# A change to a kernel

A Trainium2 kernel in raw Bass. Each change is traced through the code before it is run; then its result is given, and at the end why.

## The inputs

The reference program's inputs, by name, type and shape:

~~~text
L0_attn_x: float32 [8, 1024, 128]
L0_attn_A_log: float32 [128, 16]
L0_attn_D_param: float32 [128]
L0_attn_Wd: float32 [128, 128]
L0_attn_bd: float32 [128]
L0_attn_WB: float32 [128, 16]
L0_attn_bB: float32 [16]
L0_attn_WC: float32 [128, 16]
L0_attn_bC: float32 [16]
L0_attn_Wr: float32 [128, 4]
L0_attn_br: float32 [4]
L0_attn_up_w: float32 [4, 128, 512]
L0_attn_up_b: float32 [4, 512]
L0_attn_down_w: float32 [4, 512, 128]
L0_attn_down_b: float32 [4, 128]
L0_attn_ln_w: float32 [128]
L0_attn_ln_b: float32 [128]
L0_ffn_w_gate: int32 [384, 128]
L0_ffn_w_up: int32 [384, 128]
L0_ffn_w_down: int32 [128, 384]
~~~

## The kernel

This version passes the check below. Parts that the changes do not touch are left out, as marked.

~~~python
from contextlib import ExitStack
import numpy as np
import concourse.bass as bass
from concourse import mybir
F32 = mybir.dt.float32
F32R = mybir.dt.float32r
BF16 = mybir.dt.bfloat16
I32 = mybir.dt.int32
ALU = mybir.AluOpType
ACT = mybir.ActivationFunctionType
X = mybir.AxisListType.X
NB, L, D = 8, 1024, 128
S = 16
E, F = 4, 512
NF = F // 128
H = 384
NH = H // 128
HALF = 512
NJ = HALF // 128
EPS = 1e-5
INV127 = 1.0 / 127.0
CLIP_B, CLIP_H = 2.0, 100.0
SAFE_B, SAFE_H = 1.98, 90.0
NDECAY = 8
NPROD = 4
FIRST_FULL, LAST_FULL = 3, 6
Y_GROUPS = [(0, 3), (3, 6), (6, 8)]
DE = D + E
PE_STEPS = [
    (0, "B", "y_turn"), (1, "C", "x_turn", 0), (2, "B", "up", 0), (3, "B", "up", 1), (4, "C", "ff_up", 0),
    (5, "B", "down", 0), (7, "C", "ff_down", 0), (8, "B", "up", 2), (9, "B", "down", 1), (10, "P", "z"),
    (11, "P", "bc"), (12, "B", "up", 3), (13, "B", "down", 2), (14, "C", "x_turn", 1), (15, "B", "up", 4),
    (16, "B", "down", 3), (17, "C", "ff_up", 1), (18, "B", "up", 5), (19, "P", "b_turn"), (20, "B", "down", 4),
    (22, "B", "up", 6), (23, "C", "ff_down", 1), (25, "B", "down", 5), (26, "P", "b_spread", 0),
    (27, "P", "b_spread", 1), (27, "B", "up", 7), (28, "B", "down", 6), (30, "B", "down", 7), (31, "P", "flag"),
]
ACT_STEPS = [
    (0, "B", "y_copy"), (1, "B", "router_exp"), (2, "C", "x_high", 0), (2, "B", "silu", 0), (3, "B", "silu", 1),
    (4, "C", "gate", 0), (6, "A", "decay", 1), (8, "B", "silu", 2), (10, "P", "z_copy"), (11, "P", "bc_copy"),
    (12, "B", "silu", 3), (13, "A", "decay", 2), (13, "P", "softplus"), (13, "P", "bc_mid"), (14, "C", "x_high", 1),
    (15, "B", "silu", 4), (17, "C", "gate", 1), (18, "B", "silu", 5), (19, "A", "decay", 3), (22, "B", "silu", 6),
    (23, "P", "x_scaled"), (27, "B", "silu", 7), (28, "P", "decay_bound"), (28, "P", "decay", 0),
]
DVE_STEPS = [
    (1, "B", "router_shift"), (2, "C", "x_low", 0), (2, "C", "stats", 1, 0), (3, "B", "router_pick"),
    (4, "C", "norm", 1, 0), (5, "C", "ff_mul", 0), (7, "B", "weigh", 0), (8, "C", "ff_sum", 0),
    (9, "C", "stats", 1, 1), (10, "C", "norm", 0, 2), (11, "B", "weigh", 1), (12, "C", "norm", 1, 1),
    (14, "B", "weigh", 2), (15, "C", "x_low", 1), (16, "P", "bc_low"), (17, "B", "weigh", 3), (18, "C", "ff_mul", 1),
    (19, "B", "stats", 0, 0), (20, "P", "b_max"), (20, "P", "delta"), (21, "B", "weigh", 4), (22, "B", "norm", 0, 0),
    (24, "C", "ff_sum", 1), (26, "B", "stats", 0, 1), (26, "B", "weigh", 5), (27, "C", "norm", 1, 2),
    (27, "P", "bound", 0), (28, "P", "bound", 1), (28, "B", "norm", 0, 1), (29, "B", "weigh", 6),
    (30, "P", "majorant"), (31, "P", "flag"), (31, "B", "weigh", 7),
]
POOL_STEPS = [
    (3, "C", "rstd", 1, 0), (5, "C", "affine", 1), (8, "B", "mix", 0), (9, "C", "rstd", 0, 2), (10, "C", "rstd", 1, 1),
    (12, "B", "mix", 1), (12, "P", "bc_rest"), (15, "B", "mix", 2), (18, "B", "mix", 3), (20, "B", "rstd", 0, 0),
    (22, "B", "mix", 4), (23, "B", "affine", 0), (25, "C", "rstd", 1, 2), (27, "B", "rstd", 0, 1),
    (27, "B", "mix", 5), (28, "P", "bound_input"), (30, "B", "mix", 6), (31, "B", "mix", 7),
]
FILLS = {
    "z": ["U0", "U1"], "bc": ["U0", "U1"], "up": ["U0", "U1", "U0", "U1"], "ff_up": ["U0", "U1"] * NH,
    "down": ["D"], "ff_down": ["D"], "y_turn": ["T"] * len(Y_GROUPS), "x_turn": ["T"],
    "b_turn": ["T"], "b_spread": ["T"], "flag": ["T"],
}
class Iteration:
    def __init__(self, i):
        full = not isinstance(i, int)
        offset = {"P": 1, "A": 0, "B": -1, "C": -2}
        self.b, self.runs, self.ran = {}, {}, {}
        for stage, d in offset.items():
            self.b[stage] = i + d
            self.runs[stage] = full or 0 <= i + d < NB
            self.ran[stage] = i + d if full else min(max(i + d, 0), NB)
    def tasks(self, steps, step):
        return [t[1:] for t in steps if t[0] == step and self.runs[t[1]]]
    def fills(self, bank, stage, task, k=0):
        before, count = 0, None
        per = {"P": 0, "B": 0, "C": 0}
        for t in PE_STEPS:
            n = sum(x == bank for x in FILLS[t[2]])
            per[t[1]] += n
            if t[1:] == (stage, *task):
                count = before + k + 1
            if self.runs[t[1]]:
                before += n
        assert count is not None
        return sum(per[s] * self.ran[s] for s in per) + count
def ssm_moe_ffn_kernel(nc, xT, x, a_log, d_param, wd, bd, wbc, bbc, wr, br, up_w, up_b, down_w, down_b,
                       ln_w, ln_b, wg, wu, wdn, ident_c, sel_c, rev_c, out):
    ctx = ExitStack()
    with ctx:
        def sb(name, shape, dt=F32):
            return ctx.enter_context(nc.sbuf_tensor(name, shape, dt))
        def pb(name, shape, dt=F32):
            return ctx.enter_context(nc.psum_tensor(name, shape, dt))
        def sem(name):
            return ctx.enter_context(nc.semaphore(name))
# ... lines 98 to 101 left out
        wg_sb = sb("wg_sb", [D, H], F32R)
        wu_sb = sb("wu_sb", [D, H], F32R)
# ... lines 104 to 116 left out
        identb = sb("identb", [128, 128], BF16)
        selcol = sb("selcol", [128, 2 * S])
        sel = sb("sel", [128, 2 * S, 128], BF16)
# ... lines 120 to 140 left out
        delta = sb("delta", [D, L])
        dx = sb("dx", [D, L])
        x_again = sb("x_again", [D, L])
        decay = sb("decay", [D, NDECAY, L])
# ... lines 145 to 157 left out
        weighed = sb("weighed", [128, 2, NJ, D])
# ... lines 159 to 161 left out
        x1h = sb("x1h", [D, HALF], F32R)
        x1l = sb("x1l", [D, HALF], F32R)
        hh = sb("hh", [128, NH, HALF])
# ... lines 165 to 168 left out
        rstd = sb("rstd", [128, 2, NJ])
        psB = pb("psB", [D, L])
        psC = pb("psC", [D, L])
        bank = {n: pb("ps" + n, [128, HALF]) for n in ("U0", "U1", "D", "T")}
        filled = {n: sem(f"filled_{n}") for n in bank}
        drained = {n: sem(f"drained_{n}") for n in bank}
        consts_in = sem("consts_in")
# ... lines 176 to 190 left out
        x_scaled = sem("x_scaled")
# ... lines 192 to 195 left out
        dx_ready = sem("dx_ready")
# ... lines 197 to 200 left out
        state_ready = sem("state_ready")
# ... lines 202 to 206 left out
        router_exp = sem("router_exp")
# ... lines 208 to 212 left out
        x_high = [sem(f"x_high{c}") for c in range(2)]
        def wait(eng, s, value):
            if not isinstance(value, int) or value > 0:
                eng.wait_ge(s, value)
        def wait_apart(eng, s, value):
            eng.wait_ge(consts_in, 16)
            wait(eng, s, value)
        def iterate(eng, body):
            for i in range(-1, FIRST_FULL):
                body(Iteration(i))
            with eng.Fori(FIRST_FULL, LAST_FULL + 1) as i:
                body(Iteration(i))
            for i in range(LAST_FULL + 1, NB + 2):
                body(Iteration(i))
        def half(t, c):
            return t[:, c * HALF:(c + 1) * HALF]
        def by_token(n):
            return bank[n][:, :].rearrange("p (j d) -> p j d", j=NJ)
# ... lines 231 to 253 left out
            def body(it):
                if it.runs["P"]:
                    b = it.b["P"]
                    wait(sp_, x_scaled, 2 * b)
                    wait(sp_, dx_ready, b)
                    sp_.dma_start(xT_sb[:, :], xT[b]).then_inc(xT_in, 16)
                if it.runs["A"]:
                    b = it.b["A"]
                    wait(sp_, prod_ready, S * b)
                    wait(sp_, x_again_in, 16 * b)
                    sp_.dma_start(x_again[:, :], xT[b]).then_inc(x_again_in, 16)
                if it.runs["B"]:
                    b = it.b["B"]
                    for c in range(2):
                        wait(sp_, affine_steps[c], 3 * b)
                        sp_.dma_start(xt[:, c, :, :], x[b].rearrange("(c j p) d -> c p j d", p=128, c=2)[c]
                                      ).then_inc(xt_in[c], 16)
                if it.runs["C"]:
                    b = it.b["C"]
                    for c in range(2):
                        wait(sp_, normed[c], 3 * b + 3)
                        sp_.dma_start(out[b].rearrange("(c j p) d -> c p j d", p=128, c=2)[c], x2[:, c, :, :]
                                      ).then_inc(out_done[c], 16)
# ... lines 277 to 281 left out
        def _(pe):
            def scan_operand(it, s, which):
                b = it.b["A"]
                ps, ready, used = (psB, b_ready, inp_ready) if which == 0 else (psC, c_ready, prod_ready)
                wait(pe, used, S * b + s)
                if which == 0 and s == 0:
                    wait(pe, bc_parts_ready, b + 1)
                for c in range(2):
                    mm = pe.matmul(half(ps, c), sel[:, which * S + s, :], half(bc_parts, c), start=True, stop=True)
                mm.then_inc(ready, 1)
            def fill(it, name, stage, task, k=0):
                wait(pe, drained[name], it.fills(name, stage, task, k) - 1)
            def run(it, stage, name, *args):
                b = it.b[stage]
                task = (name, *args)
                banks = FILLS[name]
                if name in ("z", "bc"):
                    wait(pe, xT_in, 16 * (b + 1))
                    for c in range(2):
                        fill(it, banks[c], stage, task)
                        pe.matmul(bank[banks[c]][:, :], (wd_sb if name == "z" else wbc_sb)[:, :], half(xT_sb, c),
                                  start=True, stop=True).then_inc(filled[banks[c]], 1)
                if name == "b_turn":
                    wait_apart(pe, drained["U1"], it.fills("U1", "P", ("bc",)))
                    fill(it, "T", stage, task)
                    for j in range(2 * NJ):
                        mm = pe.transpose(bank["T"][:, j * 32:j * 32 + 32], bcf[0:32, j * 128:(j + 1) * 128],
                                          ident[0:32, 0:32])
                    mm.then_inc(filled["T"], 1)
                if name == "b_spread":
                    (c,) = args
# ... lines 313 to 319 left out
                if name == "flag":
                    wait(pe, flag_steps, 3 * b + 3)
                    fill(it, "T", stage, task)
                    pe.matmul(bank["T"][0:1, 0:3], ones_col[:, :], over[:, :], start=True, stop=True
                              ).then_inc(filled["T"], 1)
                if name == "y_turn":
                    wait(pe, added, S * (b + 1))
                    for n, (j0, j1) in enumerate(Y_GROUPS):
                        fill(it, "T", stage, task, n)
                        for j in range(j0, j1):
                            mm = pe.matmul(bank["T"][:, (j - j0) * DE:(j - j0 + 1) * DE],
                                           y[:, j * 128:(j + 1) * 128], ident_wr[:, :], start=True, stop=True)
                        mm.then_inc(filled["T"], 1)
                if name == "up":
                    c, e = divmod(args[0], E)
                    for f in range(NF):
                        fill(it, banks[f], stage, task, f // 2)
                        pe.matmul(bank[banks[f]][:, :], up_sb[:, e, f * 128:(f + 1) * 128], half(y, c),
                                  start=True, stop=True).then_inc(filled[banks[f]], 1)
                if name == "down":
                    k = args[0]
                    e = k % E
                    fill(it, "D", stage, task)
                    pe.matmul(bank["D"][:, :], sel[:, 0, :],
                              bias_down[:, e, :, :].rearrange("p j d -> p (j d)"), start=True, stop=False,
                              skip_group_check=True)
                    for u in ("U0", "U1"):
                        wait(pe, drained[u], it.fills(u, "B", ("up", k), 1))
                    for j in range(NJ):
                        for f in range(NF):
                            mm = pe.matmul(bank["D"][:, j * 128:(j + 1) * 128],
                                           hid[:, k % 2, f, j * 128:(j + 1) * 128], down_sb[:, e * NF + f, :],
                                           start=False, stop=(f == NF - 1), skip_group_check=True)
                    mm.then_inc(filled["D"], 1)
                if name == "x_turn":
                    (c,) = args
                    wait(pe, normed[c], 3 * b + 2)
                    fill(it, "T", stage, task)
                    for j in range(NJ):
                        mm = pe.transpose(bank["T"][:, j * 128:(j + 1) * 128], x1[:, c, j, :], ident)
                    mm.then_inc(filled["T"], 1)
                if name == "ff_up":
                    (c,) = args
                    wait(pe, drained["T"], it.fills("T", stage, ("x_turn", c)))
                    for m in range(NH):
                        for u, w in (("U0", wg_sb), ("U1", wu_sb)):
                            fill(it, u, stage, task, m)
                            pe.matmul(bank[u][:, :], w[:, m * 128:(m + 1) * 128], x1h[:, :], start=True, stop=False)
                            pe.matmul(bank[u][:, :], w[:, m * 128:(m + 1) * 128], x1l[:, :], start=False, stop=True
                                      ).then_inc(filled[u], 1)
                if name == "ff_down":
                    (c,) = args
                    wait(pe, drained["U1"], it.fills("U1", stage, ("ff_up", c), NH - 1))
                    fill(it, "D", stage, task)
                    for j in range(NJ):
# ... lines 375 to 379 left out
            def body(it):
                for s in range(S):
                    if it.runs["A"]:
                        if s == 0:
                            scan_operand(it, 0, 0)
                        scan_operand(it, s, 1)
                    for t in it.tasks(PE_STEPS, 2 * s):
                        run(it, *t)
                    if it.runs["A"] and s + 1 < S:
                        scan_operand(it, s + 1, 0)
                    for t in it.tasks(PE_STEPS, 2 * s + 1):
                        run(it, *t)
# ... lines 392 to 395 left out
        def _(act):
# ... lines 397 to 401 left out
            def run(it, stage, name, *args):
# ... lines 403 to 438 left out
                if name == "decay_bound":
                    act.wait_ge(delta_next, b + 1)
                    nc.scalar.activation(amx[:, :], next_delta[:, :], ACT.Exp, scale=a_max[:, 0:1]
                                         ).then_inc(amx_ready, 1)
                if name == "decay":
                    for s in range(4 * args[0], 4 * args[0] + 4):
                        if s == 0:
                            act.wait_ge(delta_next, b + 1)
                        wait(act, state_ready, S * b + s - NDECAY + 1)
                        nc.scalar.activation(decay[:, s % NDECAY, :], next_delta[:, :], ACT.Exp, scale=a_sb[:, s:s + 1]
                                             ).then_inc(decay_ready, 1)
                if name == "y_copy":
                    wait(act, mixed, 8 * b)
                    for n, (j0, j1) in enumerate(Y_GROUPS):
                        act.wait_ge(filled["T"], it.fills("T", "B", ("y_turn",), n))
                        nc.scalar.activation(ytok[:, j0:j1, :].rearrange("p j d -> p (j d)"),
                                             bank["T"][:, 0:(j1 - j0) * DE], ACT.Copy).then_inc(drained["T"], 1)
                if name == "router_exp":
                    act.wait_ge(router_steps, 9 * b + 3)
                    nc.scalar.activation(ex[:, :, :], rs[:, :, :], ACT.Exp).then_inc(router_exp, 1)
                if name == "silu":
                    k = args[0]
                    for f in range(NF):
                        u = FILLS["up"][f]
                        act.wait_ge(filled[u], it.fills(u, "B", ("up", k), f // 2))
                        nc.scalar.activation(hid[:, k % 2, f, :], bank[u][:, :], ACT.Silu,
                                             bias=upb_sb[:, (k % E) * NF + f:(k % E) * NF + f + 1]
                                             ).then_inc(drained[u], 1)
                if name == "x_high":
                    (c,) = args
                    act.wait_ge(filled["T"], it.fills("T", stage, ("x_turn", c)))
                    nc.scalar.activation(x1h[:, :], bank["T"][:, :], ACT.Copy).then_inc(x_high[c], 1)
                if name == "gate":
                    (c,) = args
                    for m in range(NH):
                        act.wait_ge(filled["U0"], it.fills("U0", stage, ("ff_up", c), m))
                        nc.scalar.activation(hh[:, m, :], bank["U0"][:, :], ACT.Silu, scale=INV127
                                             ).then_inc(drained["U0"], 1)
            def body(it):
                for step in range(2 * S):
                    for t in it.tasks(ACT_STEPS, step):
                        run(it, *t)
            iterate(act, body)
        @block.vector
        def _(dve):
            v = nc.vector
            steps = [0]
            def setup(ins):
                steps[0] += 1
                ins.then_inc(setup_dve, 1)
                dve.wait_ge(setup_dve, steps[0])
# ... lines 490 to 515 left out
            def wide(t, n, d):
                return t.rearrange("p (n o) -> p n o", o=1).to_broadcast([128, n, d])
            def fast_input(s):
                v.tensor_tensor(inp[:, :], dx[:, :], psB[:, :], ALU.mult).then_inc(inp_ready, 1)
            def slow_input(b, s):
                dve.wait_ge(x_again_in, 16 * (b + 1))
                v.tensor_tensor(inp[:, :], delta[:, :], psB[:, :], ALU.mult).then_inc(slow_steps, 1)
                dve.wait_ge(slow_steps, 1)
                v.tensor_scalar(inp[:, :], inp[:, :], CLIP_B, -CLIP_B, ALU.min, ALU.max).then_inc(slow_steps, 1)
                dve.wait_ge(slow_steps, 2)
                dve.sem_clear(slow_steps)
                v.tensor_tensor(inp[:, :], inp[:, :], x_again[:, :], ALU.mult).then_inc(inp_ready, 1)
            def slow_scan(s):
                a = decay[:, s % NDECAY, :]
                def step(now, before):
                    if before is None:
                        v.tensor_copy(state[:, now], inp[:, now]).then_inc(slow_steps, 1)
                    else:
                        v.scalar_tensor_tensor(out=state[:, now], in0=a[:, now], scalar=state[:, before],
                                               in1=inp[:, now], op0=ALU.mult, op1=ALU.add).then_inc(slow_steps, 1)
                    dve.wait_ge(slow_steps, 1)
                    v.tensor_scalar(state[:, now], state[:, now], CLIP_H, -CLIP_H, ALU.min, ALU.max
                                    ).then_inc(slow_steps, 1)
                    dve.wait_ge(slow_steps, 2)
                    dve.sem_clear(slow_steps)
                step(slice(0, 1), None)
                with dve.Fori(1, L) as t:
                    step(bass.ds(t, 1), bass.ds(t - 1, 1))
                v.tensor_copy(state[:, L - 1:L], state[:, L - 1:L]).then_inc(state_ready, 1)
            def run(it, stage, name, *args):
# ... lines 546 to 548 left out
                    v.tensor_reduce(bmax[:, :], bank["T"][:, 0:64 * NJ].rearrange("p (j s) -> p j s", s=32)[:, :, 0:S],
                                    X, ALU.max, apply_absolute_value=True).then_inc(drained["T"], 1)
# ... lines 551 to 559 left out
                if name == "bound":
# ... lines 561 to 564 left out
                    v.tensor_tensor_reduce(half(bnd, c), half(next_delta, c), bank["T"][:, :], 1.0, 0.0,
                                           ALU.mult, ALU.max, peak[:, c:c + 1]).then_inc(drained["T"], 1)
                if name == "majorant":
                    dve.wait_ge(amx_ready, b + 1)
                    dve.wait_ge(bnd_ready, 2 * (b + 1))
                    wait(dve, state_ready, S * b)
                    v.tensor_tensor_scan(inp[:, :], amx[:, :], bnd[:, :], 0.0, ALU.mult, ALU.add
                                         ).then_inc(flag_steps, 1)
                    dve.wait_ge(flag_steps, 3 * b + 1)
# ... lines 574 to 577 left out
                if name == "flag":
                    dve.wait_ge(filled["T"], it.fills("T", "P", ("flag",)))
                    v.tensor_reduce(clip_flag[:, :], bank["T"][0:1, 0:3], X, ALU.max).then_inc(drained["T"], 1)
                    dve.wait_ge(drained["T"], it.fills("T", "P", ("flag",)))
                if name == "router_shift":
                    dve.wait_ge(drained["T"], it.fills("T", "B", ("y_turn",), len(Y_GROUPS) - 1))
                    v.tensor_tensor(rs[:, :, :], ytok[:, :, D:DE],
                                    br_sb[:, :].rearrange("p (o e) -> p o e", o=1).to_broadcast([128, 2 * NJ, E]),
                                    ALU.add).then_inc(router_steps, 1)
# ... lines 587 to 607 left out
                if name == "weigh":
                    k = args[0]
                    c, e = divmod(k, E)
                    dve.wait_ge(filled["D"], it.fills("D", "B", ("down", k)))
                    dve.wait_ge(router_steps, 9 * (b + 1))
                    wait(dve, mixed, 8 * b + k - 1)
                    v.tensor_tensor(weighed[:, k % 2, :, :], by_token("D"),
                                    top_w[:, c * NJ:(c + 1) * NJ, e:e + 1].to_broadcast([128, NJ, D]), ALU.mult
                                    ).then_inc(drained["D"], 1)
                if name in ("stats", "ff_sum"):
                    c = args[0]
                    n = 2 if name == "ff_sum" else args[1]
# ... lines 620 to 628 left out
                        v.scalar_tensor_tensor(out=x2[:, c, :, :].rearrange("p j d -> p (j d)"), in0=bank["D"][:, :],
                                               scalar=INV127, in1=x1[:, c, :, :].rearrange("p j d -> p (j d)"),
                                               op0=ALU.mult, op1=ALU.add).then_inc(drained["D"], 1)
# ... lines 632 to 651 left out
                if name == "x_low":
                    (c,) = args
                    dve.wait_ge(x_high[c], b + 1)
                    v.tensor_tensor(x1l[:, :], bank["T"][:, :], x1h[:, :].bitcast(F32), ALU.subtract
                                    ).then_inc(drained["T"], 1)
                if name == "ff_mul":
                    (c,) = args
                    for m in range(NH):
                        dve.wait_ge(drained["U0"], it.fills("U0", stage, ("ff_up", c), m))
                        dve.wait_ge(filled["U1"], it.fills("U1", stage, ("ff_up", c), m))
                        v.scalar_tensor_tensor(out=hh[:, m, :], in0=bank["U1"][:, :], scalar=INV127, in1=hh[:, m, :],
                                               op0=ALU.mult, op1=ALU.mult).then_inc(drained["U1"], 1)
            def body(it):
                b = it.b["A"]
                if it.runs["A"]:
                    dve.wait_ge(parts_ready, b + 1)
                    v.tensor_copy(bc_parts[:, :], parts[:, :]).then_inc(bc_parts_ready, 1)
                    v.tensor_tensor(dx[:, :], next_delta[:, :], xT_sb[:, :], ALU.mult).then_inc(dx_ready, 1)
                    clips = dve.value_load(clip_flag[0:1, 0:1], min_val=0, max_val=128)
                    with dve.If(clips > 0):
                        v.tensor_copy(delta[:, :], next_delta[:, :]).then_inc(slow_steps, 1)
                        dve.wait_ge(slow_steps, 1)
                        dve.sem_clear(slow_steps)
                    with dve.Else():
                        dve.nop()
                    dve.nop()
                for s in range(S):
                    if it.runs["A"]:
                        if s == 0:
                            wait_apart(dve, dx_ready, b + 1)
                        with dve.If(clips > 0):
                            dve.wait_ge(b_ready, S * b + s + 1)
                            slow_input(b, s)
                            dve.wait_ge(decay_ready, S * b + s + 1)
                            dve.wait_ge(inp_ready, S * b + s + 1)
                            slow_scan(s)
                        with dve.Else():
                            dve.wait_ge(b_ready, S * b + s + 1)
                            fast_input(s)
                            dve.wait_ge(decay_ready, S * b + s + 1)
                            dve.wait_ge(inp_ready, S * b + s + 1)
                            v.tensor_tensor_scan(state[:, :], decay[:, s % NDECAY, :], inp[:, :], 0.0, ALU.mult,
                                                 ALU.add).then_inc(state_ready, 1)
                        dve.nop()
                    for t in it.tasks(DVE_STEPS, 2 * s):
                        run(it, *t)
                    if it.runs["A"]:
                        dve.wait_ge(c_ready, S * b + s + 1)
                        dve.wait_ge(state_ready, S * b + s + 1)
                        wait(dve, added, S * b + s - NPROD + 1)
                        v.tensor_tensor(prod[:, s % NPROD, :], state[:, :], psC[:, :], ALU.mult
                                        ).then_inc(prod_ready, 1)
                    for t in it.tasks(DVE_STEPS, 2 * s + 1):
                        run(it, *t)
            iterate(dve, body)
        @block.gpsimd
        def _(pool):
            g = nc.gpsimd
            def run(it, stage, name, *args):
                b = it.b[stage]
                if name == "bc_rest":
                    pool.wait_ge(parts_high, b + 1)
                    wait(pool, parts_ready, b)
                    g.tensor_tensor(rest[:, :], bcf[:, :], parts[:, :], ALU.subtract
                                    ).then_inc(rest_ready, 1)
                if name == "bound_input":
                    pool.wait_ge(x_scaled, 2 * b + 1)
                    for c in range(2):
                        pool.wait_ge(drained["T"], it.fills("T", "P", ("b_spread", c)))
                        g.tensor_tensor(half(bnd, c), half(bnd, c), half(x_abs, c), ALU.mult).then_inc(bnd_ready, 1)
                if name == "mix":
                    k = args[0]
                    c, e = divmod(k, E)
                    dst = moe[:, c, :, :]
                    pool.wait_ge(drained["D"], it.fills("D", "B", ("down", k)))
                    if e == 0:
                        wait(pool, affine_steps[c], 3 * b)
                        pool.wait_ge(drained["T"], it.fills("T", "B", ("y_turn",), c + 1))
                    wait(pool, mixed, 8 * b + k)
                    g.tensor_tensor(dst, ytok[:, c * NJ:(c + 1) * NJ, 0:D] if e == 0 else dst,
                                    weighed[:, k % 2, :, :], ALU.add
                                    ).then_inc(mixed, 1)
                if name == "rstd":
                    c, n = args
                    pool.wait_ge(stats_steps[c], 6 * b + 2 * n + 2)
                    wait(pool, normed[c], 3 * b + n)
                    g.tensor_tensor(rstd[:, c, :], ve[:, c, :], minus_half[:, :], ALU.pow).then_inc(rstd_ready[c], 1)
                if name == "affine":
                    (c,) = args
                    pool.wait_ge(normed[c], 3 * b + 1)
                    flat = moe[:, c, :, :]
                    lw = lnw_sb[:, :].rearrange("p (o d) -> p o d", o=1).to_broadcast([128, NJ, D])
                    lb = lnb_sb[:, :].rearrange("p (o d) -> p o d", o=1).to_broadcast([128, NJ, D])
                    g.tensor_tensor(flat, flat, lw, ALU.mult).then_inc(affine_steps[c], 1)
                    pool.wait_ge(affine_steps[c], 3 * b + 1)
                    g.tensor_tensor(flat, flat, lb, ALU.add).then_inc(affine_steps[c], 1)
                    pool.wait_ge(affine_steps[c], 3 * b + 2)
                    pool.wait_ge(xt_in[c], 16 * (b + 1))
                    g.tensor_tensor(attn[:, c, :, :], flat, xt[:, c, :, :], ALU.add).then_inc(affine_steps[c], 1)
            def body(it):
                b = it.b["A"]
                for s in range(S):
                    for t in it.tasks(POOL_STEPS, 2 * s):
                        run(it, *t)
                    if it.runs["A"]:
                        pool.wait_ge(prod_ready, S * b + s + 1)
                        if s == 0:
                            pool.wait_ge(x_scaled, 2 * (b + 1))
                        wait(pool, added, S * b + s)
                        if s == S - 1 and it.runs["B"]:
                            pool.wait_ge(filled["U1"], it.fills("U1", "B", ("up", 7), 1))
                        g.tensor_tensor((y if s == S - 1 else yacc)[:, :], prod[:, s % NPROD, :],
                                        (xD if s == 0 else yacc)[:, :], ALU.add).then_inc(added, 1)
                    for t in it.tasks(POOL_STEPS, 2 * s + 1):
                        run(it, *t)
# ... lines 767 to 769 left out
def kernel(**inputs):
# ... lines 771 to 778 left out
    sel = np.zeros((128, 2 * S), np.float32)
# ... lines 780 to 794 left out
    feed, args = {}, []
    for name, v in arrays.items():
        v = np.ascontiguousarray(v)
        feed[f"in_{name}"] = v
        args.append(nc.dram_tensor(f"in_{name}", v.shape, mybir.dt.from_np(v.dtype), kind="ExternalInput").ap())
    out = nc.dram_tensor("out", (NB, L, D), F32, kind="ExternalOutput").ap()
# ... lines 801 to 804 left out
~~~

## The check

Each version is built for the chip and then run in the instruction-level simulator with its race detector on. The run must end, and the outputs must be finite and agree with the reference within bounds. A version can fail by a data race, a semaphore race, a deadlock, NaN or inf, wrong values, a read of memory that it has not written, or a refusal by the build. The simulator fills memory that was never written with NaN and refuses most reads of bytes that still belong to an earlier tile.

## Change 1, to the kernel above

~~~diff
--- before.py
+++ after.py
@@ -27,41 +27,50 @@
 Y_GROUPS = [(0, 3), (3, 6), (6, 8)]
 DE = D + E
 PE_STEPS = [
-    (0, "B", "y_turn"), (1, "C", "x_turn", 0), (2, "B", "up", 0), (3, "B", "up", 1), (4, "C", "ff_up", 0),
-    (5, "B", "down", 0), (7, "C", "ff_down", 0), (8, "B", "up", 2), (9, "B", "down", 1), (10, "P", "z"),
-    (11, "P", "bc"), (12, "B", "up", 3), (13, "B", "down", 2), (14, "C", "x_turn", 1), (15, "B", "up", 4),
-    (16, "B", "down", 3), (17, "C", "ff_up", 1), (18, "B", "up", 5), (19, "P", "b_turn"), (20, "B", "down", 4),
-    (22, "B", "up", 6), (23, "C", "ff_down", 1), (25, "B", "down", 5), (26, "P", "b_spread", 0),
-    (27, "P", "b_spread", 1), (27, "B", "up", 7), (28, "B", "down", 6), (30, "B", "down", 7), (31, "P", "flag"),
+    (0, "C", "ff_up", 0), (1, "B", "y_turn"), (2, "B", "up", 0), (3, "B", "up", 1), (3, "C", "ff_down", 0),
+    (4, "B", "down", 0), (5, "B", "down", 1), (8, "B", "up", 2), (9, "B", "up", 3), (10, "P", "z"), (11, "P", "bc"),
+    (12, "B", "down", 2), (13, "B", "down", 3), (14, "P", "b_turn"), (15, "C", "x_turn", 1), (16, "B", "up", 4),
+    (17, "B", "up", 5), (18, "C", "ff_up", 1), (19, "B", "down", 4), (20, "B", "down", 5), (21, "C", "ff_down", 1),
+    (23, "B", "up", 6), (24, "P", "b_spread", 0), (24, "B", "up", 7), (25, "P", "b_spread", 1), (26, "B", "down", 6),
+    (29, "B", "down", 7), (30, "P", "flag"), (30, "B", "x_turn", 0),
 ]
 ACT_STEPS = [
-    (0, "B", "y_copy"), (1, "B", "router_exp"), (2, "C", "x_high", 0), (2, "B", "silu", 0), (3, "B", "silu", 1),
-    (4, "C", "gate", 0), (6, "A", "decay", 1), (8, "B", "silu", 2), (10, "P", "z_copy"), (11, "P", "bc_copy"),
-    (12, "B", "silu", 3), (13, "A", "decay", 2), (13, "P", "softplus"), (13, "P", "bc_mid"), (14, "C", "x_high", 1),
-    (15, "B", "silu", 4), (17, "C", "gate", 1), (18, "B", "silu", 5), (19, "A", "decay", 3), (22, "B", "silu", 6),
-    (23, "P", "x_scaled"), (27, "B", "silu", 7), (28, "P", "decay_bound"), (28, "P", "decay", 0),
+    (0, "C", "gate", 0), (1, "B", "y_copy"), (2, "B", "silu", 0), (3, "B", "silu", 1), (4, "B", "router_exp"),
+    (4, "A", "decay", 4, 9), (8, "B", "silu", 2), (9, "B", "silu", 3), (10, "P", "z_copy"), (11, "P", "bc_copy"),
+    (11, "A", "decay", 9, 12), (12, "P", "softplus"), (14, "P", "bc_mid"), (15, "C", "x_high", 1),
+    (16, "B", "silu", 4), (17, "B", "silu", 5), (18, "C", "gate", 1), (19, "A", "decay", 12, 16),
+    (23, "B", "silu", 6), (24, "B", "silu", 7), (24, "P", "x_scaled"), (25, "P", "decay_bound"),
+    (25, "P", "decay", 0, 4), (30, "B", "x_high", 0),
 ]
 DVE_STEPS = [
-    (1, "B", "router_shift"), (2, "C", "x_low", 0), (2, "C", "stats", 1, 0), (3, "B", "router_pick"),
-    (4, "C", "norm", 1, 0), (5, "C", "ff_mul", 0), (7, "B", "weigh", 0), (8, "C", "ff_sum", 0),
-    (9, "C", "stats", 1, 1), (10, "C", "norm", 0, 2), (11, "B", "weigh", 1), (12, "C", "norm", 1, 1),
-    (14, "B", "weigh", 2), (15, "C", "x_low", 1), (16, "P", "bc_low"), (17, "B", "weigh", 3), (18, "C", "ff_mul", 1),
-    (19, "B", "stats", 0, 0), (20, "P", "b_max"), (20, "P", "delta"), (21, "B", "weigh", 4), (22, "B", "norm", 0, 0),
-    (24, "C", "ff_sum", 1), (26, "B", "stats", 0, 1), (26, "B", "weigh", 5), (27, "C", "norm", 1, 2),
-    (27, "P", "bound", 0), (28, "P", "bound", 1), (28, "B", "norm", 0, 1), (29, "B", "weigh", 6),
-    (30, "P", "majorant"), (31, "P", "flag"), (31, "B", "weigh", 7),
+    (1, "C", "ff_mul", 0), (2, "B", "router_shift"), (2, "C", "stats", 1, 0), (4, "C", "norm", 1, 0),
+    (4, "C", "ff_sum", 0), (5, "B", "router_pick"), (5, "B", "weigh", 0), (6, "B", "weigh", 1),
+    (7, "C", "norm", 0, 2), (9, "C", "stats", 1, 1), (11, "C", "norm", 1, 1), (13, "B", "weigh", 2),
+    (14, "B", "weigh", 3), (15, "P", "b_max"), (16, "P", "bc_low"), (16, "B", "stats", 0, 0), (16, "C", "x_low", 1),
+    (18, "B", "norm", 0, 0), (19, "C", "ff_mul", 1), (20, "P", "delta"), (20, "B", "weigh", 4),
+    (21, "B", "weigh", 5), (22, "C", "ff_sum", 1), (23, "B", "stats", 0, 1), (24, "P", "bound", 0),
+    (25, "C", "norm", 1, 2), (26, "P", "bound", 1), (27, "B", "norm", 0, 1), (27, "B", "weigh", 6),
+    (29, "P", "majorant"), (30, "P", "flag"), (31, "B", "x_low", 0), (31, "B", "weigh", 7),
 ]
 POOL_STEPS = [
-    (3, "C", "rstd", 1, 0), (5, "C", "affine", 1), (8, "B", "mix", 0), (9, "C", "rstd", 0, 2), (10, "C", "rstd", 1, 1),
-    (12, "B", "mix", 1), (12, "P", "bc_rest"), (15, "B", "mix", 2), (18, "B", "mix", 3), (20, "B", "rstd", 0, 0),
-    (22, "B", "mix", 4), (23, "B", "affine", 0), (25, "C", "rstd", 1, 2), (27, "B", "rstd", 0, 1),
-    (27, "B", "mix", 5), (28, "P", "bound_input"), (30, "B", "mix", 6), (31, "B", "mix", 7),
+    (3, "C", "rstd", 1, 0), (5, "C", "rstd", 0, 2), (5, "C", "affine", 1), (7, "B", "mix", 0), (7, "B", "mix", 1),
+    (10, "C", "rstd", 1, 1), (13, "P", "bc_rest"), (14, "B", "mix", 2), (15, "B", "mix", 3), (17, "B", "rstd", 0, 0),
+    (19, "B", "affine", 0), (21, "B", "mix", 4), (22, "B", "mix", 5), (23, "C", "rstd", 1, 2),
+    (24, "B", "rstd", 0, 1), (27, "P", "bound_input"), (28, "B", "mix", 6), (31, "B", "mix", 7),
 ]
-FILLS = {
-    "z": ["U0", "U1"], "bc": ["U0", "U1"], "up": ["U0", "U1", "U0", "U1"], "ff_up": ["U0", "U1"] * NH,
-    "down": ["D"], "ff_down": ["D"], "y_turn": ["T"] * len(Y_GROUPS), "x_turn": ["T"],
-    "b_turn": ["T"], "b_spread": ["T"], "flag": ["T"],
-}
+def banks_of(task):
+    name = task[0]
+    if name in ("z", "bc"):
+        return ["U0", "U1"]
+    if name == "up":
+        return ["U0", "U1"] * (NF // 2)
+    if name == "ff_up":
+        return ["U0", "U1"] * NH
+    if name == "y_turn":
+        return ["T", "D", "T"]
+    if name == "down":
+        return ["T"] if task[1] in (0, 3, 5) else ["D"]
+    return ["D"] if name == "ff_down" else ["T"]
 class Iteration:
     def __init__(self, i):
         full = not isinstance(i, int)
@@ -73,18 +82,18 @@
             self.ran[stage] = i + d if full else min(max(i + d, 0), NB)
     def tasks(self, steps, step):
         return [t[1:] for t in steps if t[0] == step and self.runs[t[1]]]
-    def fills(self, bank, stage, task, k=0):
+    def fills(self, bank, stage=None, task=(), k=0):
         before, count = 0, None
         per = {"P": 0, "B": 0, "C": 0}
         for t in PE_STEPS:
-            n = sum(x == bank for x in FILLS[t[2]])
+            n = sum(x == bank for x in banks_of(t[2:]))
             per[t[1]] += n
             if t[1:] == (stage, *task):
                 count = before + k + 1
             if self.runs[t[1]]:
                 before += n
-        assert count is not None
-        return sum(per[s] * self.ran[s] for s in per) + count
+        assert count is not None or stage is None
+        return sum(per[s] * self.ran[s] for s in per) + (count or 0)
 def ssm_moe_ffn_kernel(nc, xT, x, a_log, d_param, wd, bd, wbc, bbc, wr, br, up_w, up_b, down_w, down_b,
                        ln_w, ln_b, wg, wu, wdn, ident_c, sel_c, rev_c, out):
     ctx = ExitStack()
@@ -214,9 +223,6 @@
         def wait(eng, s, value):
             if not isinstance(value, int) or value > 0:
                 eng.wait_ge(s, value)
-        def wait_apart(eng, s, value):
-            eng.wait_ge(consts_in, 16)
-            wait(eng, s, value)
         def iterate(eng, body):
             for i in range(-1, FIRST_FULL):
                 body(Iteration(i))
@@ -294,7 +300,7 @@
             def run(it, stage, name, *args):
                 b = it.b[stage]
                 task = (name, *args)
-                banks = FILLS[name]
+                banks = banks_of(task)
                 if name in ("z", "bc"):
                     wait(pe, xT_in, 16 * (b + 1))
                     for c in range(2):
@@ -302,8 +308,9 @@
                         pe.matmul(bank[banks[c]][:, :], (wd_sb if name == "z" else wbc_sb)[:, :], half(xT_sb, c),
                                   start=True, stop=True).then_inc(filled[banks[c]], 1)
                 if name == "b_turn":
-                    wait_apart(pe, drained["U1"], it.fills("U1", "P", ("bc",)))
+                    wait(pe, drained["U1"], it.fills("U1", "P", ("bc",)))
                     fill(it, "T", stage, task)
+                    pe.matmul(bank["T"][:, 0:1], identb[:, :], identb[:, 0:1], start=True, stop=True)
                     for j in range(2 * NJ):
                         mm = pe.transpose(bank["T"][:, j * 32:j * 32 + 32], bcf[0:32, j * 128:(j + 1) * 128],
                                           ident[0:32, 0:32])
@@ -325,11 +332,12 @@
                 if name == "y_turn":
                     wait(pe, added, S * (b + 1))
                     for n, (j0, j1) in enumerate(Y_GROUPS):
-                        fill(it, "T", stage, task, n)
+                        t = banks[n]
+                        fill(it, t, stage, task, n // 2)
                         for j in range(j0, j1):
-                            mm = pe.matmul(bank["T"][:, (j - j0) * DE:(j - j0 + 1) * DE],
+                            mm = pe.matmul(bank[t][:, (j - j0) * DE:(j - j0 + 1) * DE],
                                            y[:, j * 128:(j + 1) * 128], ident_wr[:, :], start=True, stop=True)
-                        mm.then_inc(filled["T"], 1)
+                        mm.then_inc(filled[t], 1)
                 if name == "up":
                     c, e = divmod(args[0], E)
                     for f in range(NF):
@@ -339,18 +347,19 @@
                 if name == "down":
                     k = args[0]
                     e = k % E
-                    fill(it, "D", stage, task)
-                    pe.matmul(bank["D"][:, :], sel[:, 0, :],
+                    d = banks[0]
+                    fill(it, d, stage, task)
+                    pe.matmul(bank[d][:, :], sel[:, 0, :],
                               bias_down[:, e, :, :].rearrange("p j d -> p (j d)"), start=True, stop=False,
                               skip_group_check=True)
                     for u in ("U0", "U1"):
                         wait(pe, drained[u], it.fills(u, "B", ("up", k), 1))
                     for j in range(NJ):
                         for f in range(NF):
-                            mm = pe.matmul(bank["D"][:, j * 128:(j + 1) * 128],
+                            mm = pe.matmul(bank[d][:, j * 128:(j + 1) * 128],
                                            hid[:, k % 2, f, j * 128:(j + 1) * 128], down_sb[:, e * NF + f, :],
                                            start=False, stop=(f == NF - 1), skip_group_check=True)
-                    mm.then_inc(filled["D"], 1)
+                    mm.then_inc(filled[d], 1)
                 if name == "x_turn":
                     (c,) = args
                     wait(pe, normed[c], 3 * b + 2)
@@ -360,13 +369,14 @@
                     mm.then_inc(filled["T"], 1)
                 if name == "ff_up":
                     (c,) = args
-                    wait(pe, drained["T"], it.fills("T", stage, ("x_turn", c)))
-                    for m in range(NH):
-                        for u, w in (("U0", wg_sb), ("U1", wu_sb)):
-                            fill(it, u, stage, task, m)
-                            pe.matmul(bank[u][:, :], w[:, m * 128:(m + 1) * 128], x1h[:, :], start=True, stop=False)
-                            pe.matmul(bank[u][:, :], w[:, m * 128:(m + 1) * 128], x1l[:, :], start=False, stop=True
-                                      ).then_inc(filled[u], 1)
+                    wait(pe, drained["T"], it.fills("T", stage, ("x_turn", c)) if c else it.fills("T"))
+                    for n in range(2 * NH):
+                        w, m = (wg_sb, wu_sb)[n // NH], n % NH
+                        u = banks[n]
+                        fill(it, u, stage, task, n // 2)
+                        pe.matmul(bank[u][:, :], w[:, m * 128:(m + 1) * 128], x1h[:, :], start=True, stop=False)
+                        pe.matmul(bank[u][:, :], w[:, m * 128:(m + 1) * 128], x1l[:, :], start=False, stop=True
+                                  ).then_inc(filled[u], 1)
                 if name == "ff_down":
                     (c,) = args
                     wait(pe, drained["U1"], it.fills("U1", stage, ("ff_up", c), NH - 1))
@@ -441,7 +451,7 @@
                     nc.scalar.activation(amx[:, :], next_delta[:, :], ACT.Exp, scale=a_max[:, 0:1]
                                          ).then_inc(amx_ready, 1)
                 if name == "decay":
-                    for s in range(4 * args[0], 4 * args[0] + 4):
+                    for s in range(*args):
                         if s == 0:
                             act.wait_ge(delta_next, b + 1)
                         wait(act, state_ready, S * b + s - NDECAY + 1)
@@ -450,16 +460,17 @@
                 if name == "y_copy":
                     wait(act, mixed, 8 * b)
                     for n, (j0, j1) in enumerate(Y_GROUPS):
-                        act.wait_ge(filled["T"], it.fills("T", "B", ("y_turn",), n))
+                        t = banks_of(("y_turn",))[n]
+                        act.wait_ge(filled[t], it.fills(t, "B", ("y_turn",), n // 2))
                         nc.scalar.activation(ytok[:, j0:j1, :].rearrange("p j d -> p (j d)"),
-                                             bank["T"][:, 0:(j1 - j0) * DE], ACT.Copy).then_inc(drained["T"], 1)
+                                             bank[t][:, 0:(j1 - j0) * DE], ACT.Copy).then_inc(drained[t], 1)
                 if name == "router_exp":
                     act.wait_ge(router_steps, 9 * b + 3)
                     nc.scalar.activation(ex[:, :, :], rs[:, :, :], ACT.Exp).then_inc(router_exp, 1)
                 if name == "silu":
                     k = args[0]
                     for f in range(NF):
-                        u = FILLS["up"][f]
+                        u = banks_of(("up", k))[f]
                         act.wait_ge(filled[u], it.fills(u, "B", ("up", k), f // 2))
                         nc.scalar.activation(hid[:, k % 2, f, :], bank[u][:, :], ACT.Silu,
                                              bias=upb_sb[:, (k % E) * NF + f:(k % E) * NF + f + 1]
@@ -471,9 +482,10 @@
                 if name == "gate":
                     (c,) = args
                     for m in range(NH):
-                        act.wait_ge(filled["U0"], it.fills("U0", stage, ("ff_up", c), m))
-                        nc.scalar.activation(hh[:, m, :], bank["U0"][:, :], ACT.Silu, scale=INV127
-                                             ).then_inc(drained["U0"], 1)
+                        u, nth = f"U{m % 2}", m // 2
+                        act.wait_ge(filled[u], it.fills(u, stage, ("ff_up", c), nth))
+                        nc.scalar.activation(hh[:, m, :], bank[u][:, :], ACT.Silu, scale=INV127
+                                             ).then_inc(drained[u], 1)
             def body(it):
                 for step in range(2 * S):
                     for t in it.tasks(ACT_STEPS, step):
@@ -567,7 +579,7 @@
                 if name == "majorant":
                     dve.wait_ge(amx_ready, b + 1)
                     dve.wait_ge(bnd_ready, 2 * (b + 1))
-                    wait(dve, state_ready, S * b)
+                    wait(dve, state_ready, S * b - 1)
                     v.tensor_tensor_scan(inp[:, :], amx[:, :], bnd[:, :], 0.0, ALU.mult, ALU.add
                                          ).then_inc(flag_steps, 1)
                     dve.wait_ge(flag_steps, 3 * b + 1)
@@ -580,7 +592,7 @@
                     v.tensor_reduce(clip_flag[:, :], bank["T"][0:1, 0:3], X, ALU.max).then_inc(drained["T"], 1)
                     dve.wait_ge(drained["T"], it.fills("T", "P", ("flag",)))
                 if name == "router_shift":
-                    dve.wait_ge(drained["T"], it.fills("T", "B", ("y_turn",), len(Y_GROUPS) - 1))
+                    dve.wait_ge(drained["T"], it.fills("T", "B", ("y_turn",), 1))
                     v.tensor_tensor(rs[:, :, :], ytok[:, :, D:DE],
                                     br_sb[:, :].rearrange("p (o e) -> p o e", o=1).to_broadcast([128, 2 * NJ, E]),
                                     ALU.add).then_inc(router_steps, 1)
@@ -608,12 +620,13 @@
                 if name == "weigh":
                     k = args[0]
                     c, e = divmod(k, E)
-                    dve.wait_ge(filled["D"], it.fills("D", "B", ("down", k)))
+                    (d,) = banks_of(("down", k))
+                    dve.wait_ge(filled[d], it.fills(d, "B", ("down", k)))
                     dve.wait_ge(router_steps, 9 * (b + 1))
                     wait(dve, mixed, 8 * b + k - 1)
-                    v.tensor_tensor(weighed[:, k % 2, :, :], by_token("D"),
+                    v.tensor_tensor(weighed[:, k % 2, :, :], by_token(d),
                                     top_w[:, c * NJ:(c + 1) * NJ, e:e + 1].to_broadcast([128, NJ, D]), ALU.mult
-                                    ).then_inc(drained["D"], 1)
+                                    ).then_inc(drained[d], 1)
                 if name in ("stats", "ff_sum"):
                     c = args[0]
                     n = 2 if name == "ff_sum" else args[1]
@@ -657,10 +670,11 @@
                 if name == "ff_mul":
                     (c,) = args
                     for m in range(NH):
-                        dve.wait_ge(drained["U0"], it.fills("U0", stage, ("ff_up", c), m))
-                        dve.wait_ge(filled["U1"], it.fills("U1", stage, ("ff_up", c), m))
-                        v.scalar_tensor_tensor(out=hh[:, m, :], in0=bank["U1"][:, :], scalar=INV127, in1=hh[:, m, :],
-                                               op0=ALU.mult, op1=ALU.mult).then_inc(drained["U1"], 1)
+                        gate, up = f"U{m % 2}", f"U{(m + NH) % 2}"
+                        dve.wait_ge(drained[gate], it.fills(gate, stage, ("ff_up", c), m // 2))
+                        dve.wait_ge(filled[up], it.fills(up, stage, ("ff_up", c), (m + NH) // 2))
+                        v.scalar_tensor_tensor(out=hh[:, m, :], in0=bank[up][:, :], scalar=INV127, in1=hh[:, m, :],
+                                               op0=ALU.mult, op1=ALU.mult).then_inc(drained[up], 1)
             def body(it):
                 b = it.b["A"]
                 if it.runs["A"]:
@@ -677,16 +691,17 @@
                     dve.nop()
                 for s in range(S):
                     if it.runs["A"]:
-                        if s == 0:
-                            wait_apart(dve, dx_ready, b + 1)
                         with dve.If(clips > 0):
                             dve.wait_ge(b_ready, S * b + s + 1)
+                            dve.wait_ge(dx_ready, b + 1)
                             slow_input(b, s)
                             dve.wait_ge(decay_ready, S * b + s + 1)
                             dve.wait_ge(inp_ready, S * b + s + 1)
                             slow_scan(s)
                         with dve.Else():
                             dve.wait_ge(b_ready, S * b + s + 1)
+                            if s == 0:
+                                dve.wait_ge(dx_ready, b + 1)
                             fast_input(s)
                             dve.wait_ge(decay_ready, S * b + s + 1)
                             dve.wait_ge(inp_ready, S * b + s + 1)
@@ -723,10 +738,11 @@
                     k = args[0]
                     c, e = divmod(k, E)
                     dst = moe[:, c, :, :]
-                    pool.wait_ge(drained["D"], it.fills("D", "B", ("down", k)))
+                    (d,) = banks_of(("down", k))
+                    pool.wait_ge(drained[d], it.fills(d, "B", ("down", k)))
                     if e == 0:
                         wait(pool, affine_steps[c], 3 * b)
-                        pool.wait_ge(drained["T"], it.fills("T", "B", ("y_turn",), c + 1))
+                        pool.wait_ge(drained["T"], it.fills("T", "B", ("y_turn",), 1))
                     wait(pool, mixed, 8 * b + k)
                     g.tensor_tensor(dst, ytok[:, c * NJ:(c + 1) * NJ, 0:D] if e == 0 else dst,
                                     weighed[:, k % 2, :, :], ALU.add
~~~

### Trace

1. Hunks in order:
- The four step tables are reordered. `x_turn 0`, `x_high 0` and `x_low 0` move to stage B, steps 30/31. Decay takes ranges.
- `FILLS` becomes `banks_of`: y_turn uses T,D,T; down 0, 3 and 5 use T.
- `fills` may return a total.
- `wait_apart` is removed; b_turn gains a one-column matmul.
- y_turn and down index their bank; ff_up issues all of wg, then all of wu.
- gate, silu, y_copy, weigh, ff_mul and mix follow the new banks.
- majorant waits `S * b - 1`; router_shift and mix wait y_turn index 1.
- The `dx_ready` wait moves inside both branches.

2. ff_up. n=0..5 fills U0,U1,U0,U1,U0,U1 with index n//2 = 0,0,1,1,2,2, holding g0,g1,g2,u0,u1,u2. gate reads m=0: U0/0, m=1: U1/0, m=2: U0/1. ff_mul reads `(m + NH) // 2`: U1/1, U0/2, U1/2. All match. The `drained` increments chain: U1 gets ACT g1, DVE u0, DVE u2, and each fill waits for the previous drain.

3. Can ff_up 0 lock PE at step 0? n=5 needs u0 drained by ff_mul at DVE step 1, after scan 0 and prod 0. `scan_operand(it, 0, 0)` and `scan_operand(it, s, 1)` precede the step-0 tasks, so b_ready and c_ready arrive. For c=1 at step 18, DVE must reach 19: b operand 9 was issued after PE step 16's tasks, c operand 9 at the top of step 18. No cycle.

4. ff_down waits `drained["U1"]` index 2 (ff_mul m=2), while hh[:,1] was signalled on U0. At c=1 no U0 fill lies between. ff_mul m=1 is issued earlier on the same vector queue, which the Trainium skill (PSUM, engine vs sequencer instructions) calls strict FIFO, and m=2's increment fires on completion. m=2 then implies m=1, if completion follows that FIFO; this stays a small residue.

5. y_turn: n=0 T/0, n=1 D/0, n=2 T/1, 396 columns at most. router_shift waits T/1 and reads ytok 3..5, signalled on D. Those come from three ACT copies in order, T/1 the last, so this rests on the same queue argument. mix 0 and mix 4 use the same count.

6. T order on PE: y_turn twice, down 0 (4), down 3 (13), b_turn (14), x_turn 1 (15), down 5 (20), b_spread 0 (24), b_spread 1 (25), flag (30), x_turn 0 (30). Drains: y_copy, weigh 0 (5), weigh 3 (14), b_max (15), x_low 1 (16), weigh 5 (21), bound 0 (24), bound 1 (26), flag (30), x_low 0 (31). Same order.
D: y_turn, ff_down 0, down 1, 2, 4, ff_down 1, down 6, 7; drains y_copy, ff_sum 0, weigh 1, 2, 4, ff_sum 1, weigh 6, 7. Equal as well.

7. Tight spots. PE 14 waits weigh 3 at DVE 14, which needs b operand 7, issued after PE 12's tasks. PE 15 waits b_max at DVE 15, needing c operand 7, issued at the top of 14. PE 25 waits bound 0 at DVE 24, needing b operand 12, issued after 22. PE 30 flag waits majorant at DVE 29; x_turn 0 then waits flag at DVE 30, which needs b operand 15, issued after 28. None closes a ring.

8. Moved x_turn 0, batch b in stage B: `wait(pe, normed[c], 3 * b + 2)` is met by norm 0 1 at DVE 27. Does x_high 0 overwrite x1h while ff_up 1 reads it? It waits the x_turn fill, issued after ff_up 1 on PE, and the Trainium skill (TensorE) says matmuls complete in program order. x_low 0 follows x_high, so x1l is covered. In the next iteration ff_up 0 waits `it.fills("T")`, all T fills of earlier iterations, including x_low 0's drain. At i=2, ran is P 3, B 1, C 0, so the total includes x_turn 0 of batch 0; at i=9, ran is P 8, B 8, C 7. In the Fori the same linear form gives i+1, i-1, i-2. Correct.

9. U banks on PE: ff_up 0, up 0..3, z, bc, up 4, 5, ff_up 1, up 6, 7; ACT reads in the same order. hid slots: silu 2 waits up 2's fill, after down 0 on PE; silu 3 after down 1; silu 4 after down 2; silu 5 (17) after down 3 (13); silu 6 (23) after down 4 (19); silu 7 (24) after down 5 (20). Slots are free each time.

10. weighed: weigh k waits mixed 8b+k-1. weigh 1 needs only 8b. weigh 2 (13) needs mix 0, Pool 7. weigh 5 (21) needs mix 3, Pool 15; weigh 7 (31) needs mix 5, Pool 22. Pool rstd 0 2 at 5 needs ff_sum 0 at DVE 4, which needs ff_down 0 at PE 3. Reachable.

11. Decay: P 0..3 at 25, A 4..8 at 4, 9..11 at 11, 12..15 at 19, covering 0..15 once. s=8 waits state 1; s=11 waits state 4; s=15 waits state 8. s=9 is needed at DVE 18, s=12 at 24. P s=3 waits S*b-4, already met near DVE 24. Does the next delta at DVE 20 overwrite next_delta before decay 12..15? Its waits are left out; the relative steps 19 and 20 are unchanged.

12. majorant at 29 runs after s=14, when state_ready is S*(b-1)+15 = S*b-1, exactly the new wait. Old S*b would hang. It writes inp between scans 14 and 15; scan 14 has finished. Then fast_input for s=15 overwrites inp after `dve.wait_ge(flag_steps, 3 * b + 1)`. Any reader of inp in the left-out lines precedes it on the same DVE queue, but needs a wait or an explicit drain of its own, which those lines would have to hold.

13. b_turn's added matmul: identb 128x128 bf16 stationary, one column moving, fp32 column 0 of T, after the T drain. The first transpose overwrites that column, so no reader sees it. Legal.

14. The `dx_ready` wait stands before `fast_input` at s=0 and before every slow_input. The value is b+1 and the semaphore only grows, so repeats pass. The extra consts_in wait carried no dependency.

15. flag at DVE 30 writes clip_flag before the next iteration's `value_load`, and waits its own drain. router_exp at ACT 4 needs router_steps 9b+3; shift at DVE 2 and pick at 5 leave it between them, as before. Which of them supplies the third count is partly left out.

16. Weighing: banks, counts and step order agree for first, middle and last iterations, and no certain fault appears. The riskiest new access is ff_down 1 reading hh[:,1], closed by `wait(pe, drained["U1"], it.fills("U1", stage, ("ff_up", c), NH - 1))` plus vector queue order. A race through that or through inp is the residual. The forecast is a pass.

Verdict before the run: it passes the check (chance of passing: 80 in 100).

### Result

The version passed the check.

## Why change 1 passed

A near version deadlocked:

~~~text
DeadlockException: Deadlock detected!
simulate(): machine quiescent with 19 timeline(s) still parked — deadlock:
  core 0 I-2687: parked on SemWait { wait: SyncWait { sync_type: semaphore, id: 103, ant_name: Some("filled_T"), wait_mode: sem_ge_imm, wait_value: Some(9), wait_reg: None }, receive_overhead_ns: 8 }
  core 0 I-355: parked on SemWait { wait: SyncWait { sync_type: semaphore, id: 129, ant_name: Some("flag_steps"), wait_mode: sem_ge_imm, wait_value: Some(6), wait_reg: None }, receive_overhead_ns: 12 }
[cut]
~~~

From that version to this one:

~~~diff
--- before.py
+++ after.py
@@ -580,5 +580,5 @@
                     dve.wait_ge(amx_ready, b + 1)
                     dve.wait_ge(bnd_ready, 2 * (b + 1))
-                    wait(dve, state_ready, S * b)
+                    wait(dve, state_ready, S * b - 1)
                     v.tensor_tensor_scan(inp[:, :], amx[:, :], bnd[:, :], 0.0, ALU.mult, ALU.add
                                          ).then_inc(flag_steps, 1)
~~~

The riskiest place is `majorant`, which this change moves from DVE step 30 to step 29. Odd step 2s+1 runs after scan s, so step 29 follows scan 14. By then stage A has raised `state_ready` to S*(b-1)+15 = S*b-1, where b is the majorant's batch. The wait `wait(dve, state_ready, S * b - 1)` asks for exactly that count.

The near version asked for S*b. Only scan 15 supplies that increment, and it sits later in the same vector queue, so the engine would wait for itself. Batch 0 escapes because `wait` skips the value 0. Batch 1 asks for 16 with 15 reached.

The message fits. `flag_steps` 6 is 3*1+3, PE's wait before the batch 1 flag matmul. `filled_T` 9 is likely `y_copy` of batch 0 one iteration later, since two P batches give eight T fills and `y_turn` makes the ninth. Neither parked line printed is the DVE wait itself. The list is cut, so that link comes from the code.

The lower count keeps `inp` safe as well. Scan 14 has finished reading it, and `dve.wait_ge(flag_steps, 3 * b + 1)` holds `fast_input` of s=15 until the majorant's scan is done. The deciding rule, that an engine cannot wait for an increment queued behind the wait, comes from the code and agrees with the message.

The trace in hindsight. Step 12 decided it: it derived S*b-1 after scan 14 and said the old S*b would hang, which the near version's run bears out. Recounted values that hold include P 3, B 1, C 0 at i=2, 396 columns in `y_turn`, and the `S * b - 4` wait of decay 3. Steps 11 and 12 leaned on left-out lines for the `delta` waits and for other readers of `inp`; step 15 did so for the third router count. Steps 4 and 5 rested on vector and scalar queue order. The race detector accepted these in the simulator. The pass settles nothing about `hh[:,1]` on a chip.

To carry over. When a task moves to an earlier step of an engine's schedule, recount every wait in it whose semaphore that same engine raises. An awaited increment that this engine itself supplies must come from an instruction ahead of the new place, checked for the first batch whose wait is not skipped.
